# A change to a kernel

A Trainium2 kernel in raw Bass. Each change is traced through the code before it is run; then its result is given, and at the end why.

## The inputs

From the reference program:

~~~python
kernel_name = 'mk_gnn_preln_d2_gnn_r64_7be0e9'
~~~

The reference program's inputs, by name, type and shape:

~~~text
x: float32 [100000, 64]
src: int32 [50000]
dst: int32 [50000]
edge_attr_16: float32 [50000, 16]
L0_gnn_W_l: float32 [64, 384]
L0_gnn_W_r: float32 [64, 384]
L0_gnn_att: float32 [6, 64]
L0_gnn_bias: float32 [64]
L1_gnn_W: float32 [80, 64]
L1_gnn_b: float32 [64]
~~~

## The kernel

This version passes the check below. Parts that the changes do not touch are left out, as marked.

~~~python
import math
from contextlib import ExitStack
import concourse.bass as bass
from concourse import mybir
F32 = mybir.dt.float32
BF16 = mybir.dt.bfloat16
I32 = mybir.dt.int32
U32 = mybir.dt.uint32
ALU = mybir.AluOpType
ACT = mybir.ActivationFunctionType
AX = mybir.AxisListType
P = 128
EPS = 1e-5
BIG = 1e30
SELU_L = 1.0507009873554805
SELU_A = 1.6732632423543772
SELU_LA = SELU_L * SELU_A
LN_EXP_SET = 6
class Chain:
    def __init__(self, eng, sem):
        self.eng, self.sem, self.start, self.n = eng, sem, 0, 0
    def turn(self, i, per_loop):
        self.start, self.n, self.per_loop = self.base + i * per_loop, 0, per_loop
    def enter(self):
        self.base = self.start + self.n
    def leave(self, turns):
        assert self.n == self.per_loop, (self.n, self.per_loop)
        self.start, self.n = self.base + turns * self.per_loop, 0
    def mark(self, ins):
        ins.then_inc(self.sem, 1)
        self.n += 1
        return self.n
    def wait(self, n):
        self.eng.wait_ge(self.sem, self.start + n)
    def step(self, ins):
        self.wait(self.mark(ins))
def gnn_program(nc, x, src, dst, edge_attr, w_l, w_r, att, bias0, w1, bias1, out):
    N, D = x.shape
    E = src.shape[0]
    H = att.shape[0]
    EW = edge_attr.shape[1]
    KW = D + EW
    CT = 4
    PER = 2 * CT
    TURNS = -(-E // (P * PER))
    T = TURNS * PER
    FULL = E // T
    REST = E - FULL * T
    HD = H * D
    NZ = HD // P
    ROWS = 8
    BLOCK = 2 * ROWS * P
    LAST = N - BLOCK
    assert (TURNS - 1) * BLOCK < N <= TURNS * BLOCK and NZ == 3 and FULL == P - 1
    h1_table = nc.dram_tensor("h1_table", (N, D), F32).ap()
    stash = nc.dram_tensor("stash", (P, T, 3 * D), F32).ap()
    x1_edges = nc.dram_tensor("x1_edges", (P, T, D), F32).ap()
    h1_edges = nc.dram_tensor("h1_edges", (P, T, D), F32).ap()
    keep = ExitStack()
    last_row = [N - 1]
    def sb(name, shape, dt=F32, ctx=keep):
        return ctx.enter_context(nc.sbuf_tensor(name, shape, dt))
    def sem(name):
        return keep.enter_context(nc.semaphore(name))
    def exists(i, c):
        return not isinstance(i, int) or 0 <= 2 * i + c < 2 * TURNS
    def ago(i, c, k):
        return i + (c - k) // 2, (c - k) % 2
    def wait_from(eng, semaphore, value):
        if not isinstance(value, int) or value > 0:
            eng.wait_ge(semaphore, value)
    def r3(ap, f):
        return ap.rearrange("p (r f) -> p r f", f=f)
    with keep:
# ... lines 75 to 112 left out
        with ExitStack() as own:
            def tmp(name, shape, dt=F32):
                return sb(name, shape, dt, own)
# ... lines 116 to 122 left out
            bidf = tmp("bidf", [P, 2])
            before = tmp("before", [P, P])
            dg = tmp("dg", [P, 2, P])
            eq = tmp("eq", [P, P])
# ... lines 127 to 132 left out
            rows_ps = own.enter_context(nc.psum_tensor("rows_ps", [P, 2, P], F32))
# ... lines 134 to 139 left out
            def _(pool):
                nc.gpsimd.memset(src_i[:, :], 0).then_inc(zeroed, 1)
                nc.gpsimd.memset(dst_i[:, :], N).then_inc(zeroed, 1)
                for t in (att_blk[:, :, :], base_w[:, :], w1_blk[:, :]):
                    nc.gpsimd.memset(t, 0.0).then_inc(zeroed, 1)
                nc.gpsimd.memset(ident[:, :], 0.0).then_inc(pooled, 1)
                nc.gpsimd.memset(before[:, :], 1.0).then_inc(pooled, 1)
                pool.wait_ge(pooled, 2)
                nc.gpsimd.affine_select(out=ident[:, :], in_=ident[:, :], compare_op=ALU.not_equal, fill=1.0,
                                        base=0, pattern=[[-1, P]], channel_multiplier=1).then_inc(pooled, 1)
                nc.gpsimd.affine_select(out=before[:, :], in_=before[:, :], compare_op=ALU.is_gt, fill=0.0,
                                        base=0, pattern=[[-1, P]], channel_multiplier=1).then_inc(pooled, 1)
            @block.sync
# ... lines 153 to 158 left out
                def load(to, what):
                    sp.dma_start(to, what).then_inc(loaded_w, 16)
                    n_w[0] += 16
# ... lines 162 to 176 left out
            def _(pe):
                pe.wait_ge(diag, 1)
                nc.tensor.matmul(rows_ps[:, :, :], ones[:, :], dg[:, :, :], start=True, stop=True).then_inc(rowed, 1)
            @block.vector
            def _(dve):
# ... lines 182 to 216 left out
                for pen, k, row, own_node in ((pen_a, 0, row_a, a), (pen_a, 1, row_b, a),
# ... lines 218 to 220 left out
                    if pen is pen_a and k == 0:
                        do.step(v.tensor_tensor(same_aa[:, :], eq[:, :], ident[:, :], ALU.subtract))
                        do.step(v.tensor_tensor(eq[:, :], eq[:, :], before[:, :], ALU.mult))
                        do.step(v.tensor_reduce(cnt[:, 0:1], eq[:, :], AX.X, ALU.add))
                    if pen is pen_b and k == 0:
# ... lines 226 to 263 left out
        with ExitStack() as own:
            def tmp(name, shape, dt=F32):
                return sb(name, shape, dt, own)
            def pair(name, shape, dt=F32):
                return [tmp(f"{name}{c}", shape, dt) for c in range(2)]
            R2 = 2 * ROWS
            idx_c = pair("idx_c", [P, CT, 2], U32)
            xe = pair("xe", [P, CT, 2, D])
            xd = pair("xd", [P, ROWS, D])
            he = pair("he", [P, CT * 2 * D])
            hd = pair("hd", [P, ROWS * D])
            h1 = pair("h1", [P, ROWS * D])
            stats = pair("stats", [P, R2, 6])
            sumq = pair("sumq", [P, R2, 2])
            diff = pair("diff", [P, R2])
            var = pair("var", [P, R2])
            lnv = pair("lnv", [P, R2])
            rstd = pair("rstd", [P, R2])
            stats1 = pair("stats1", [P, ROWS, 6])
            sumq1 = pair("sumq1", [P, ROWS, 2])
            diff1 = pair("diff1", [P, ROWS])
            var1 = pair("var1", [P, ROWS])
            lnv1 = pair("lnv1", [P, ROWS])
            rstd1 = pair("rstd1", [P, ROWS])
            xc = [tmp(f"xc{k}", [P, ROWS, D]) for k in range(4)]
            heT = pair("heT", [P, CT * P])
            hdT = pair("hdT", [P, ROWS * D])
            relu_z = pair("relu_z", [P, 2 * NZ, CT * P])
            scoreT = pair("scoreT", [P, CT * P])
            gexp = pair("gexp", [P, ROWS * D])
            grelu = pair("grelu", [P, ROWS * D])
            x1 = pair("x1", [P, ROWS, D])
            res = pair("res", [P, ROWS * D])
            def ps(name, shape):
                return own.enter_context(nc.psum_tensor(name, shape, F32))
            tr_e = ps("tr_e", [P, CT * P])
            tr_d = ps("tr_d", [P, CT * P])
            z_ps = [ps(f"z_ps{k}", [P, CT * P]) for k in range(3)]
            sc_ps = ps("sc_ps", [P, CT * P])
            sel_ps = ps("sel_ps", [P, CT, 2 * H])
            mm_d = ps("mm_d", [P, ROWS * D])
            idx_ready, gathered, x_ready, x_stashed, h_stashed, h1_stored, out_stored = (
                [sem(f"{n}{c}") for c in range(2)] for n in
                ("idx_ready", "gathered", "x_ready", "x_stashed", "h_stashed", "h1_stored", "out_stored"))
            hd_tr, hd_T, mm_ready = (
                [sem(f"{n}{layer}") for layer in range(2)] for n in ("hd_transposed", "hdT_ready", "mm_ready"))
            (mm_read, var_ready, rstd_ready, h_ready, he_tr, he_T, z_ready, relu_ready, round_ready, scoreT_ready,
             sel_ready, scores_done, gat_act, x1_ready, var1_ready,
             rstd1_ready, h1_ready, res_ready, dve_step, act_step) = (sem(n) for n in (
                 "mm_read", "var_ready", "rstd_ready", "h_ready", "he_transposed", "heT_ready", "z_ready", "relu_ready",
                 "round_ready", "scoreT_ready", "sel_ready", "scores_done",
                 "gat_act", "x1_ready", "var1_ready", "rstd1_ready", "h1_ready",
                 "res_ready", "dve_step", "act_step"))
            block = own.enter_context(nc.Block())
            LASTI = TURNS - 1
            def kth(i, c):
                return 2 * i + (c + 1)
            def nodes(i):
                return LAST if isinstance(i, int) and i == LASTI else i * BLOCK
            def dense_rows(dram, i, c):
                return dram[bass.ds(nodes(i), BLOCK), :].rearrange("(p u) f -> p u f", u=2 * ROWS)[:, c * ROWS:(c + 1) * ROWS, :]
            @block.gpsimd
            def _(pool):
                last_row[0] = pool.to_reg(N - 1)
                def gathers(i, c):
                    pool.wait_ge(idx_ready[c], 16 * (i + 1))
                    pool.sem_inc(admitted, 1)
                    for j in range(CT):
                        for s in range(2):
                            nc.gpsimd.indirect_dma_start(
                                xe[c][:, j, s, :], None, x,
                                bass.IndirectOffsetOnAxis(ap=idx_c[c][:, j, s:s + 1], axis=0),
                                bounds_check=last_row[0], oob_is_err=False).then_inc(gathered[c], 16)
                for c in range(2):
                    gathers(0, c)
                with pool.Fori(1, TURNS) as i:
                    for c in range(2):
                        pool.wait_ge(h_ready, 2 * i + (c - 1))
                        pool.wait_ge(x_stashed[c], 16 * i)
                        gathers(i, c)
            @block.sync
            def _(sp):
                def load_idx(i, c):
                    sp.dma_start(idx_c[c][:, :, :], gather_idx[:, bass.ds(i * PER + CT * c, CT), :]).then_inc(idx_ready[c], 16)
                def load_x(i, c):
                    sp.dma_start(xd[c][:, :, :], dense_rows(x, i, c)).then_inc(x_ready[c], 16)
                def stashes(i, c):
                    sp.wait_ge(h_ready, kth(i, c))
                    sp.dma_start(stash[:, bass.ds(i * PER + CT * c, CT), 0:2 * D], r3(he[c][:, :], 2 * D)).then_inc(h_stashed[c], 16)
                    sp.dma_start(stash[:, bass.ds(i * PER + CT * c, CT), 2 * D:3 * D], xe[c][:, :, 1, :]).then_inc(x_stashed[c], 16)
                def store(i, c, ready, dram, rows, stored):
                    sp.wait_ge(ready, kth(i, c))
                    if isinstance(i, int) and i == LASTI:
                        for k in range(2):
                            sp.wait_ge(stored[k], 16 * LASTI)
                    sp.dma_start(dense_rows(dram, i, c), r3(rows[c][:, :], D)).then_inc(stored[c], 16)
                def turn(i):
                    for c in range(2):
                        j, d = ago(i, c, -3)
                        if exists(j, d):
                            wait_from(sp, gathered[d], 32 * CT * j)
                            load_idx(j, d)
                        if exists(*ago(i, c, 2)):
                            store(i - 1, c, res_ready, out, res, out_stored)
                        if exists(*ago(i, c, -2)):
                            sp.wait_ge(x1_ready, kth(i, c))
                            load_x(i + 1, c)
                        if exists(*ago(i, c, -1)):
                            stashes(*ago(i, c, -1))
                        if exists(*ago(i, c, 1)):
                            store(*ago(i, c, 1), h1_ready, h1_table, h1, h1_stored)
                for c in range(2):
                    load_idx(0, c)
                    load_x(0, c)
                wait_from(sp, gathered[0], 32 * CT)
                load_idx(1, 0)
                stashes(0, 0)
                turn(0)
                with sp.Fori(1, LASTI - 1) as i:
                    turn(i)
                turn(LASTI - 1)
                turn(LASTI)
                turn(TURNS)
                for c in range(2):
                    for s in (x_stashed, h_stashed, h1_stored, out_stored):
                        sp.wait_ge(s[c], 16 * TURNS)
            @block.tensor
            def _(pe):
                t = nc.tensor
                def transpose_e(i, c):
                    pe.wait_ge(h_ready, kth(i, c))
                    wait_from(pe, he_T, 2 * i + c)
                    for j in range(CT):
                        ins = t.transpose(tr_e[:, j * P:(j + 1) * P], he[c][:, j * P:(j + 1) * P], ident[:, :])
                    ins.then_inc(he_tr, 1)
                def before_this(i, c, layer, done):
                    if layer == 0:
                        wait_from(pe, done[1], 2 * i + (c - 2))
                    elif exists(*ago(i, c, -2)):
                        pe.wait_ge(done[0], 2 * i + (c + 3))
                    else:
                        pe.wait_ge(done[0], 2 * TURNS)
                def transpose_d(i, c, layer):
                    if layer == 0:
                        pe.wait_ge(h_ready, kth(i, c))
                    else:
                        pe.wait_ge(h1_ready, kth(i, c))
                    before_this(i, c, layer, hd_T)
                    h = (hd, h1)[layer][c]
                    for j in range(ROWS // 2):
                        ins = t.transpose(tr_d[:, j * P:(j + 1) * P], h[:, j * P:(j + 1) * P], ident[:, :])
                    ins.then_inc(hd_tr[layer], 1)
                def dense_mm(i, c, layer):
                    pe.wait_ge(hd_T[layer], kth(i, c))
                    before_this(i, c, layer, (mm_read, res_ready))
                    t.matmul(mm_d[:, :], ones16[:, :], bias_parts[:, layer, :], start=True, stop=False)
                    for j in range(ROWS // 2):
                        ins = t.matmul(mm_d[:, j * P:(j + 1) * P], hdT[c][:, j * P:(j + 1) * P],
                                       (mean_blk, w1_blk)[layer][:, :], start=False, stop=(j == ROWS // 2 - 1))
                    ins.then_inc(mm_ready[layer], 1)
                ORDER = [(0, 0), (0, 2), (1, 0), (1, 2), (0, 1), (1, 1)]
                def project(i, c, part):
                    if part == 0:
                        pe.wait_ge(he_T, kth(i, c))
                    for n in range(3 * part, 3 * part + 3):
                        kind, z = ORDER[n]
                        pe.wait_ge(relu_ready, 12 * i + 6 * c + n + 1)
                        t.matmul(z_ps[n % 3][:, :], (w_edge, w_self)[kind][:, z * P:(z + 1) * P], heT[c][:, :],
                                 start=True, stop=True).then_inc(z_ready, 1)
                def rounds(i, c):
                    pe.wait_ge(relu_ready, 12 * i + 6 * c + 6 + 3)
                    for g, (n, z) in enumerate(((0, 0), (1, 2), (2, 0), (3, 2))):
                        t.matmul(sc_ps[32 * g:32 * g + 32, :], att_blk[:, z, :], relu_z[c][:, n, :], start=True, stop=False)
                    t.matmul(sc_ps[0:32, :], att_blk[:, 1, :], relu_z[c][:, 4, :], start=False, stop=True)
                    t.matmul(sc_ps[32:64, :], lin_e[:, :], heT[c][:, :], start=False, stop=True)
                    t.matmul(sc_ps[64:96, :], att_blk[:, 1, :], relu_z[c][:, 5, :], start=False, stop=True)
                    t.matmul(sc_ps[96:128, :], lin_s[:, :], heT[c][:, :], start=False, stop=True).then_inc(round_ready, 1)
                def select_scores(i, c):
                    pe.wait_ge(scoreT_ready, kth(i, c))
                    wait_from(pe, scores_done, 2 * i + c)
                    for j in range(CT):
                        ins = t.matmul(sel_ps[:, j, :], scoreT[c][:, j * P:(j + 1) * P], select[:, :], start=True, stop=True)
                    ins.then_inc(sel_ready, 1)
                def turn(i):
                    for c in range(2):
                        now, previous, older = (exists(*ago(i, c, k)) for k in range(3))
                        if now:
                            transpose_d(i, c, 0)
                            transpose_e(i, c)
                        if previous:
                            rounds(*ago(i, c, 1))
                        if now:
                            project(i, c, 0)
                            dense_mm(i, c, 0)
                        if older:
                            transpose_d(i - 1, c, 1)
                        if now:
                            project(i, c, 1)
                        if previous:
                            select_scores(*ago(i, c, 1))
                        if older:
                            dense_mm(i - 1, c, 1)
                turn(0)
                with pe.Fori(1, TURNS) as i:
                    turn(i)
                turn(TURNS)
            @block.scalar
            def _(act):
                a = nc.scalar
                own_step = Chain(act, act_step)
                def rstds(i, c, layer):
                    v, l, r = ((var, lnv, rstd), (var1, lnv1, rstd1))[layer]
                    act.wait_ge((var_ready, var1_ready)[layer], kth(i, c))
                    n = own_step.mark(a.activation(l[c][:, :], v[c][:, :], ACT.Ln, bias=eps[:, :], scale=1.0 / D))
                    own_step.wait(n)
                    a.activation(r[c][:, :], l[c][:, :], ACT.Exp, scale=-0.5).then_inc((rstd_ready, rstd1_ready)[layer], 1)
                def copy_e(i, c):
                    act.wait_ge(he_tr, kth(i, c))
                    a.activation(heT[c][:, :], tr_e[:, :], ACT.Copy).then_inc(he_T, 1)
                def copy_d(i, c, layer):
                    act.wait_ge(hd_tr[layer], kth(i, c))
                    a.activation(hdT[c][:, :], tr_d[:, :], ACT.Copy).then_inc(hd_T[layer], 1)
                def relus(i, c, which):
                    for n in which:
                        act.wait_ge(z_ready, 12 * i + 6 * c + n + 1)
                        a.activation(relu_z[c][:, n, :], z_ps[n % 3][:, :], ACT.Relu, scale=0.8).then_inc(relu_ready, 1)
                def copy_scores(i, c):
                    act.wait_ge(round_ready, kth(i, c))
                    a.activation(scoreT[c][:, :], sc_ps[:, :], ACT.Copy).then_inc(scoreT_ready, 1)
                def selu_parts(i, c):
                    act.wait_ge(mm_ready[0], kth(i, c))
                    a.activation(grelu[c][:, :], mm_d[:, :], ACT.Relu, scale=SELU_L).then_inc(gat_act, 1)
                    a.activation(gexp[c][:, :], mm_d[:, :], ACT.Exp, bias=log_la[:, :]).then_inc(mm_read, 1)
                def turn(i):
                    for c in range(2):
                        now, previous, following = exists(i, c), exists(*ago(i, c, 1)), exists(*ago(i, c, -1))
                        if now:
                            copy_d(i, c, 0)
                            copy_e(i, c)
                        if previous:
                            copy_scores(*ago(i, c, 1))
                        if now:
                            relus(i, c, (0, 1, 2))
                            selu_parts(i, c)
                        if exists(*ago(i, c, 2)):
                            copy_d(i - 1, c, 1)
                        if now:
                            relus(i, c, (3, 4))
                        if following:
                            rstds(*ago(i, c, -1), 0)
                        if now:
                            relus(i, c, (5,))
                        if previous:
                            rstds(*ago(i, c, 1), 1)
                act.add_instruction(mybir.InstLoadActFuncSet(
                    name=nc.get_next_instruction_name(), act_func_set_id=LN_EXP_SET, ins=[], outs=[]))
                act.sem_inc(relu_ready, 3)
                rstds(0, 0, 0)
                turn(0)
                own_step.enter()
                with act.Fori(1, LASTI) as i:
                    own_step.turn(i - 1, 4)
                    turn(i)
                own_step.leave(LASTI - 1)
                turn(LASTI)
                turn(TURNS)
            @block.vector
            def _(dve):
                v = nc.vector
                do = Chain(dve, dve_step)
                def mid(ap):
                    return ap.unsqueeze(2).to_broadcast([P, ROWS, D])
                def centre(to, sq, rows):
                    return do.mark(v.scalar_tensor_tensor(to, mid(sq), -0.5, rows, ALU.mult, ALU.add))
                def scale(to, cen, r):
                    return v.scalar_tensor_tensor(to, cen, 0.0, mid(r), ALU.max, ALU.mult)
                def halves(st, sq, df):
                    do.wait(do.n)
                    nd = do.mark(v.tensor_tensor(df[:, :], st[:, :, 1], st[:, :, 4], ALU.subtract))
                    do.mark(v.tensor_tensor(sq[:, :, :], st[:, :, 1:3], st[:, :, 4:6], ALU.add))
                    return nd
                def between(nd, df, va):
                    do.wait(nd)
                    return do.mark(v.scalar_tensor_tensor(va[:, :], df[:, :], D / 4.0, df[:, :], ALU.mult, ALU.mult))
                def total(n, sq, va, signal):
                    do.wait(n)
                    v.tensor_tensor(va[:, :], va[:, :], sq[:, :, 1], ALU.add).then_inc(signal, 1)
                def dense_stats(i, c):
                    dve.wait_ge(x_ready[c], 16 * (i + 1))
                    for r in range(ROWS):
                        v.bn_stats(stats[c][:, r, :], xd[c][:, r, :])
                def edge_stats(i, c):
                    dve.wait_ge(gathered[c], 32 * CT * (i + 1))
                    for r in range(ROWS):
                        ins = v.bn_stats(stats[c][:, ROWS + r, :], xe[c][:, r // 2, r % 2, :])
                    do.mark(ins)
                    return halves(stats[c], sumq[c], diff[c])
                def norm_between(i, c, nd):
                    n = between(nd, diff[c], var[c])
                    wait_from(dve, h_ready, 2 * i + c)
                    do.wait(n - 1)
                    nx = centre(xc[0][:, :, :], sumq[c][:, 0:ROWS, 0], xd[c][:, :, :])
                    total(n, sumq[c], var[c], var_ready)
                    centre(xc[1][:, :, :], sumq[c][:, ROWS:R2, 0], xe[c][:, :, :, :].rearrange("p j s f -> p (j s) f"))
                    return nx
                def norm_dense(i, c, nx):
                    do.wait(nx)
                    dve.wait_ge(rstd_ready, kth(i, c))
                    scale(r3(hd[c][:, :], D), xc[0][:, :, :], rstd[c][:, 0:ROWS])
                def norm_edges(i, c, nx):
                    do.wait(nx + 1)
                    wait_from(dve, h_stashed[c], 16 * i)
                    scale(r3(he[c][:, :], D), xc[1][:, :, :], rstd[c][:, ROWS:R2]).then_inc(h_ready, 1)
                def residual(i, c):
                    dve.wait_ge(gat_act, kth(i, c))
                    return do.mark(v.scalar_tensor_tensor(xc[2][:, :, :], xd[c][:, :, :], -SELU_LA, r3(grelu[c][:, :], D), ALU.add, ALU.add))
                def add_selu(i, c, n):
                    do.wait(n)
                    dve.wait_ge(mm_read, kth(i, c))
                    wait_from(dve, res_ready, 2 * i + (c - 1))
                    v.scalar_tensor_tensor(x1[c][:, :, :], r3(gexp[c][:, :], D), SELU_LA, xc[2][:, :, :], ALU.min, ALU.add).then_inc(x1_ready, 1)
                def x1_stats(i, c):
                    dve.wait_ge(x1_ready, kth(i, c))
                    for r in range(ROWS):
                        ins = v.bn_stats(stats1[c][:, r, :], x1[c][:, r, :])
                    do.mark(ins)
                    return halves(stats1[c], sumq1[c], diff1[c])
                def norm1_between(i, c, nd):
                    n = between(nd, diff1[c], var1[c])
                    do.wait(nd + 1)
                    wait_from(dve, h1_ready, 2 * i + c)
                    centre(xc[3][:, :, :], sumq1[c][:, :, 0], x1[c][:, :, :])
                    total(n, sumq1[c], var1[c], var1_ready)
                def norm1_apply(i, c):
                    do.wait(do.n)
                    dve.wait_ge(rstd1_ready, kth(i, c))
                    wait_from(dve, h1_stored[c], 16 * i)
                    scale(r3(h1[c][:, :], D), xc[3][:, :, :], rstd1[c][:, :]).then_inc(h1_ready, 1)
                def keep_scores(i, c):
                    dve.wait_ge(sel_ready, kth(i, c))
                    v.tensor_copy(scores[:, :, bass.ds(i * PER + CT * c, CT)].rearrange("p g t -> p t g"), sel_ps[:, :, :]).then_inc(scores_done, 1)
                def dense_out(i, c):
                    dve.wait_ge(mm_ready[1], kth(i, c))
                    wait_from(dve, out_stored[c], 16 * i)
                    v.scalar_tensor_tensor(r3(res[c][:, :], D), r3(mm_d[:, :], D), 0.0, x1[c][:, :, :], ALU.max, ALU.add).then_inc(res_ready, 1)
                def turn(i):
                    for c in range(2):
                        now, previous, following = exists(i, c), exists(*ago(i, c, 1)), exists(*ago(i, c, -1))
                        before, after = ago(i, c, 1), ago(i, c, -1)
                        if following:
                            dense_stats(*after)
                            nd = edge_stats(*after)
                        if previous:
                            keep_scores(*before)
                        if following:
                            nx = norm_between(*after, nd)
                        if now:
                            n = residual(i, c)
                        if following:
                            norm_dense(*after, nx)
                        if exists(*ago(i, c, 2)):
                            dense_out(i - 1, c)
                        if now:
                            add_selu(i, c, n)
                        if following:
                            norm_edges(*after, nx)
                        if previous:
                            norm1_apply(*before)
                        if now:
                            norm1_between(i, c, x1_stats(i, c))
                dense_stats(0, 0)
                nx = norm_between(0, 0, edge_stats(0, 0))
                norm_dense(0, 0, nx)
                norm_edges(0, 0, nx)
                turn(0)
                do.enter()
                with dve.Fori(1, LASTI) as i:
                    do.turn(i - 1, 24)
                    turn(i)
                do.leave(LASTI - 1)
                turn(LASTI)
                turn(TURNS)
        with ExitStack() as own:
            def tmp(name, shape, dt=F32):
                return sb(name, shape, dt, own)
            HT = H * T
            pen_same = tmp("pen_same", [P, H, T])
            pen_next = tmp("pen_next", [P, H, T])
            one_same = tmp("one_same", [P, H, T])
            one_next = tmp("one_next", [P, H, T])
            pen_first = tmp("pen_first", [P, T])
            pen_last = tmp("pen_last", [P, T])
            top = tmp("top", [P, H, T])
            fwd = tmp("fwd", [P, H, T])
            bwd = tmp("bwd", [P, H, T])
            ends = tmp("ends", [P, 2, H])
            spread = tmp("spread", [P, 2 * H, P])
            cand = tmp("cand", [P, 2, H, P])
            best2 = tmp("best2", [P, 2, H])
            border_best = tmp("border_best", [P, 2, H])
            border_more = tmp("border_more", [P, 2, H])
            spread_ps = own.enter_context(nc.psum_tensor("spread_ps", [P, 4, 4, P], F32))
            sums_ps = own.enter_context(nc.psum_tensor("sums_ps", [P, 2, H], F32))
            step, spread_ready, rows_ready, shifted, exp_ready, ends_ready, sums_ready = (
                sem(n) for n in ("softmax_step", "spread_ready", "best_rows_ready", "shifted", "exp_ready",
                                 "ends_ready", "border_sums_ready"))
            block = own.enter_context(nc.Block())
            def flat(t):
                return t[:, :, :].rearrange("p h t -> p (h t)")
            def back(t):
                return flat(t)[:, ::-1]
            @block.tensor
            def _(pe):
                pe.wait_ge(spread_ready, 1)
                for k in range(3):
                    ins = nc.tensor.matmul(spread_ps[:, k, :, :], ones[:, :], spread[:, 4 * k:4 * k + 4, :], start=True, stop=True)
                ins.then_inc(rows_ready, 1)
                pe.wait_ge(ends_ready, 1)
                for k, (from_first, from_last) in enumerate(((same_aa, same_ba), (same_ab, same_bb))):
                    nc.tensor.matmul(sums_ps[:, k, :], from_first[:, :], ends[:, 0, :], start=True, stop=False)
                    ins = nc.tensor.matmul(sums_ps[:, k, :], from_last[:, :], ends[:, 1, :], start=False, stop=True)
                ins.then_inc(sums_ready, 1)
            @block.scalar
            def _(act):
                act.wait_ge(shifted, 1)
                nc.scalar.activation(scores[:, :, :], scores[:, :, :], ACT.Exp).then_inc(exp_ready, 1)
            @block.vector
            def _(dve):
                v = nc.vector
                do = Chain(dve, step)
                def heads(ap):
                    return ap.unsqueeze(1).to_broadcast([P, H, T])
                edge_s, self_s = scores[:, 0:H, :], scores[:, H:2 * H, :]
                v.tensor_scalar(pen_same[:, :, :], heads(masks[:, :, 0]), 1.0, BIG, ALU.subtract, ALU.mult)
                v.tensor_scalar(pen_next[:, :, :], heads(same_next[:, :]), 1.0, BIG, ALU.subtract, ALU.mult)
                v.tensor_copy(one_same[:, :, :], heads(masks[:, :, 0]))
                v.tensor_copy(one_next[:, :, :], heads(same_next[:, :]))
                v.tensor_scalar(pen_first[:, :], is_first[:, :], 1.0, BIG, ALU.subtract, ALU.mult)
                v.tensor_scalar(pen_last[:, :], is_last[:, :], 1.0, BIG, ALU.subtract, ALU.mult)
                do.step(v.tensor_tensor(top[:, :, :], edge_s, self_s, ALU.max))
                v.tensor_tensor_scan(flat(fwd), flat(pen_same), flat(top), -BIG, ALU.add, ALU.max)
                do.step(v.tensor_tensor_scan(back(bwd), back(pen_next), back(top), -BIG, ALU.add, ALU.max))
                v.tensor_copy(ends[:, 0, :], bwd[:, :, 0])
                do.step(v.tensor_copy(ends[:, 1, :], fwd[:, :, T - 1]))
                v.tensor_tensor(spread[:, :, :], ident[:, :].unsqueeze(1).to_broadcast([P, 2 * H, P]),
                                ends[:, :, :].rearrange("p k h -> p (k h)").unsqueeze(2).to_broadcast([P, 2 * H, P]),
                                ALU.mult).then_inc(spread_ready, 1)
                do.step(v.tensor_tensor(top[:, :, :], fwd[:, :, :], bwd[:, :, :], ALU.max))
                dve.wait_ge(rows_ready, 1)
                for k, pen in enumerate((pen_a, pen_b)):
                    for piece in range(2):
                        for h in range(H):
                            row = piece * H + h
                            ins = v.tensor_tensor(cand[:, piece, h, :], spread_ps[:, row // 4, row % 4, :], pen[:, piece, :], ALU.add)
                    do.step(ins)
                    do.step(v.tensor_reduce(best2[:, :, :], cand[:, :, :, :], AX.X, ALU.max))
                    do.step(v.tensor_tensor(border_best[:, k, :], best2[:, 0, :], best2[:, 1, :], ALU.max))
                for k, pen in enumerate((pen_first, pen_last)):
                    for h in range(H):
                        ins = v.scalar_tensor_tensor(top[:, h, :], pen[:, :], border_best[:, k, h:h + 1], top[:, h, :], ALU.add, ALU.max)
                    do.step(ins)
                v.tensor_tensor(edge_s, edge_s, top[:, :, :], ALU.subtract)
                v.tensor_tensor(self_s, self_s, top[:, :, :], ALU.subtract).then_inc(shifted, 1)
                dve.wait_ge(exp_ready, 1)
                v.tensor_tensor_scan(flat(fwd), flat(one_same), edge_s.rearrange("p h t -> p (h t)"), 0.0, ALU.mult, ALU.add)
                do.step(v.tensor_tensor_scan(back(bwd), back(one_next), edge_s.rearrange("p h t -> p (h t)")[:, ::-1], 0.0, ALU.mult, ALU.add))
                v.tensor_copy(ends[:, 0, :], bwd[:, :, 0])
                v.tensor_copy(ends[:, 1, :], fwd[:, :, T - 1]).then_inc(ends_ready, 1)
                do.step(v.tensor_tensor(top[:, :, :], fwd[:, :, :], bwd[:, :, :], ALU.add))
                do.step(v.tensor_tensor(top[:, :, :], top[:, :, :], edge_s, ALU.subtract))
                do.step(v.tensor_tensor(top[:, :, :], top[:, :, :], self_s, ALU.add))
                dve.wait_ge(sums_ready, 1)
                do.step(v.tensor_copy(border_more[:, :, :], sums_ps[:, :, :]))
                for k, mask in enumerate((is_first, is_last)):
                    for h in range(H):
                        ins = v.scalar_tensor_tensor(top[:, h, :], mask[:, :], border_more[:, k, h:h + 1], top[:, h, :], ALU.mult, ALU.add)
                    do.step(ins)
                do.step(v.tensor_scalar(top[:, :, :], top[:, :, :], 1e-16, None, ALU.add))
                do.step(v.reciprocal(top[:, :, :], top[:, :, :]))
                do.step(v.tensor_tensor(alpha[:, :, :].rearrange("p t h -> p h t"), edge_s, top[:, :, :], ALU.mult))
        with ExitStack() as own:
            def tmp(name, shape, dt=F32):
                return sb(name, shape, dt, own)
            def pair(name, shape, dt=F32):
                return [tmp(f"m_{name}{c}", shape, dt) for c in range(2)]
            hrow = pair("hrow", [P, CT, 3 * D])
            xrow = pair("xrow", [P, CT, D])
            idx_c = pair("idx", [P, CT], U32)
            mask_c = pair("mask", [P, CT, 2])
            hdiff = pair("hdiff", [P, CT, D])
            wdiff = pair("wdiff", [P, CT, H, D])
            parts = pair("parts", [P, (NZ + 1) * P])
            run = pair("run", [P, CT, D])
            gat = pair("gat", [P, CT, D])
            gexp = pair("gexp", [P, CT, D])
            grelu = pair("grelu", [P, CT, D])
            half = tmp("m_half", [P, CT, D])
            cen = tmp("m_cen", [P, CT, D])
            border = tmp("m_border", [P, 2, D])
            x1 = pair("x1", [P, CT, D])
            stats = pair("stats", [P, CT, 6])
            sumq = pair("sumq", [P, CT, 2])
            diff = pair("diff", [P, CT])
            sqd = pair("sqd", [P, CT])
            var = pair("var", [P, CT])
            lnv = pair("lnv", [P, CT])
            rstd = pair("rstd", [P, CT])
            h1 = pair("h1", [P, CT, D])
            tr = [own.enter_context(nc.psum_tensor(f"m_tr{k}", [P, (NZ + 1) * P], F32)) for k in range(2)]
            mm = [own.enter_context(nc.psum_tensor(f"m_mm{k}", [P, CT, 2, D], F32)) for k in range(2)]
            ext_ps = own.enter_context(nc.psum_tensor("m_ext", [P, 2, D], F32))
# ... lines 775 to 783 left out
            def kth(i, c):
                return 2 * i + (c + 1)
            def cols(i, c):
                return bass.ds(i * PER + CT * c, CT)
            def scatter(table, idx, rows_ap, done):
                nc.gpsimd.indirect_dma_start(table, bass.IndirectOffsetOnAxis(ap=idx, axis=0), rows_ap, None,
                                             bounds_check=last_row[0], oob_is_err=False).then_inc(done, 16)
            @block.gpsimd
            def _(pool):
# ... lines 793 to 813 left out
                def load_h(i, c):
                    sp.dma_start(hrow[c][:, :, 0:2 * D], stash[:, cols(i, c), 0:2 * D]).then_inc(hrow_ready[c], 16)
                def load_x(i, c):
                    sp.dma_start(xrow[c][:, :, :], stash[:, cols(i, c), 2 * D:3 * D]).then_inc(xrow_ready[c], 16)
                def load_idx(i, c):
                    sp.dma_start(idx_c[c][:, :], scatter_idx[:, cols(i, c)]).then_inc(sidx_ready[c], 16)
                def store_x1(i, c):
                    sp.wait_ge(x1_ready, kth(i, c))
                    sp.dma_start(x1_edges[:, cols(i, c), :], x1[c][:, :, :]).then_inc(x1_stored[c], 16)
                def store_h1(i, c):
                    sp.wait_ge(h1_ready, kth(i, c))
                    sp.dma_start(h1_edges[:, cols(i, c), :], h1[c][:, :, :]).then_inc(h1_stored[c], 16)
# ... lines 826 to 859 left out
                def transposes(i, n):
                    c, j = divmod(n, CT)
                    if j == 0:
                        pe.wait_ge(hrow_ready[c], 16 * (i + 1))
                        pe.wait_ge(wdiff_ready, kth(i, c))
                    wd = wdiff[c][:, j, :, :].rearrange("p h f -> p (h f)")
                    for z in range(NZ):
                        t.transpose(tr[n % 2][:, z * P:(z + 1) * P], wd[:, z * P:(z + 1) * P], ident[:, :])
                    t.transpose(tr[n % 2][:, NZ * P:], hrow[c][:, j, D:3 * D], ident[:, :]).then_inc(tr_ready, 1)
                def products(i, n):
                    c, j = divmod(n, CT)
                    pe.wait_ge(parts_ready, 8 * i + n + 1)
                    for z in range(NZ):
                        t.matmul(mm[c][:, j, 0, :], parts[n % 2][:, z * P:(z + 1) * P], w_msg[:, z, :],
                                 start=(z == 0), stop=(z == NZ - 1))
                    t.matmul(mm[c][:, j, 1, :], parts[n % 2][:, NZ * P:], base_w[:, :],
                             start=True, stop=True).then_inc(mm_ready, 1)
                pe.wait_ge(row_consts, 4)
                def turn(i, first=False):
                    for n in range(PER):
                        transposes(i, n)
                        if n:
                            products(i, n - 1)
                        elif not first:
                            products(i - 1, PER - 1)
# ... lines 885 to 900 left out
            def _(act):
                a = nc.scalar
                own_step = Chain(act, act_step)
                def copies(i, n):
                    act.wait_ge(tr_ready, 8 * i + n + 1)
                    a.activation(parts[n % 2][:, :], tr[n % 2][:, :], ACT.Copy).then_inc(parts_ready, 1)
                def selu_parts(i, c, k=CT):
                    act.wait_ge(gat_ready, kth(i, c))
                    a.activation(gexp[c][:, 0:k, :], gat[c][:, 0:k, :], ACT.Exp).then_inc(gat_act, 1)
                    a.activation(grelu[c][:, 0:k, :], gat[c][:, 0:k, :], ACT.Relu, scale=SELU_L).then_inc(gat_act, 1)
                def rstds(i, c, k=CT):
                    act.wait_ge(var_ready, kth(i, c))
                    own_step.step(a.activation(lnv[c][:, 0:k], var[c][:, 0:k], ACT.Ln, bias=eps[:, :], scale=1.0 / D))
                    a.activation(rstd[c][:, 0:k], lnv[c][:, 0:k], ACT.Exp, scale=-0.5).then_inc(rstd_ready, 1)
                def turn(i):
                    for c in range(2):
                        if exists(i, c):
                            copies(i, CT * c)
                        if exists(*ago(i, c, 2)):
                            rstds(*ago(i, c, 2))
                        if exists(i, c):
                            copies(i, CT * c + 1)
# ... lines 923 to 937 left out
                selu_parts(TURNS, 0, 2)
                rstds(TURNS, 0, 2)
            @block.vector
            def _(dve):
                v = nc.vector
                do = Chain(dve, dve_step)
                def mid(ap, k):
                    return ap.unsqueeze(2).to_broadcast([P, k, D])
                def weigh(i, c):
                    dve.wait_ge(hrow_ready[c], 16 * (i + 1))
                    n = do.mark(v.tensor_tensor(hdiff[c][:, :, :], hrow[c][:, :, 0:D], hrow[c][:, :, D:2 * D], ALU.subtract))
                    wait_from(dve, gat_ready, 2 * i + (c - 1))
                    do.mark(v.tensor_copy(mask_c[c][:, :, :], masks[:, cols(i, c), :]))
                    do.wait(n)
                    v.tensor_tensor(wdiff[c][:, :, :, :], hdiff[c][:, :, :].unsqueeze(2).to_broadcast([P, CT, H, D]),
                                    alpha[:, cols(i, c), :].unsqueeze(3).to_broadcast([P, CT, H, D]), ALU.mult).then_inc(wdiff_ready, 1)
                def running_sums(i, c):
                    do.wait(do.n)
                    dve.wait_ge(mm_ready, 8 * i + CT * (c + 1))
                    for j in range(CT):
                        before = run[c][:, j - 1, :] if j else run[1 - c][:, CT - 1, :]
                        if j:
                            do.wait(do.n - 1)
                        do.mark(v.scalar_tensor_tensor(run[c][:, j, :], before, mask_c[c][:, j, 0:1], mm[c][:, j, 0, :], ALU.mult, ALU.add))
                        if j:
                            do.wait(do.n - 1)
# ... lines 964 to 966 left out
                def selu_residual(i, c, x1_to, k=CT):
# ... lines 968 to 983 left out
                    st, sq, df, dd, va = stats[c][:, 0:k, :], sumq[c][:, 0:k, :], diff[c][:, 0:k], sqd[c][:, 0:k], var[c][:, 0:k]
                    nd = do.mark(v.tensor_tensor(df, st[:, :, 1], st[:, :, 4], ALU.subtract))
                    do.mark(v.tensor_tensor(sq, st[:, :, 1:3], st[:, :, 4:6], ALU.add))
                    do.wait(nd)
                    do.step(v.scalar_tensor_tensor(dd, df, D / 4.0, df, ALU.mult, ALU.mult))
                    v.tensor_tensor(va, dd, sq[:, :, 1], ALU.add).then_inc(var_ready, 1)
                def apply(i, c, x1_from, h1_to, k=CT):
                    wait_from(dve, h1_ready, 2 * i + c)
                    n = do.mark(v.scalar_tensor_tensor(cen[:, 0:k, :], mid(sumq[c][:, 0:k, 0], k), -0.5, x1_from, ALU.mult, ALU.add))
                    do.wait(n)
                    dve.wait_ge(rstd_ready, kth(i, c))
                    if k == CT:
                        wait_from(dve, scattered[c], 16 * CT * i)
                        wait_from(dve, h1_stored[c], 16 * i)
                    v.scalar_tensor_tensor(h1_to, cen[:, 0:k, :], 0.0, mid(rstd[c][:, 0:k], k), ALU.max, ALU.mult).then_inc(h1_ready, 1)
                def turn(i):
                    for c in range(2):
                        if exists(*ago(i, c, 1)):
                            running_sums(*ago(i, c, 1))
                        if exists(*ago(i, c, 2)):
                            apply(i - 1, c, x1[c][:, :, :], h1[c][:, :, :])
                        if exists(*ago(i, c, -1)):
                            weigh(*ago(i, c, -1))
                        if exists(*ago(i, c, 1)):
                            j, d = ago(i, c, 1)
                            selu_residual(j, d, x1[d][:, :, :])
# ... lines 1010 to 1025 left out
        with ExitStack() as own:
            def tmp(name, shape, dt=F32):
                return sb(name, shape, dt, own)
            def pair(name, shape, dt=F32):
                return [tmp(f"n_{name}{c}", shape, dt) for c in range(2)]
# ... lines 1031 to 1043 left out
            tr_g = [own.enter_context(nc.psum_tensor(f"n_trg{k}", [KW, CT * P], F32)) for k in range(2)]
            tr_h = [own.enter_context(nc.psum_tensor(f"n_trh{k}", [P, CT * D], F32)) for k in range(2)]
            mm = [own.enter_context(nc.psum_tensor(f"n_mm{k}", [P, 2, CT, D], F32)) for k in range(2)]
            ext_ps = own.enter_context(nc.psum_tensor("n_ext", [P, 2, D], F32))
# ... lines 1048 to 1057 left out
                def gathers(i, c):
                    pool.wait_ge(gidx_ready[c], 16 * (i + 1))
                    pool.sem_inc(admitted, 1)
                    for j in range(CT):
                        nc.gpsimd.indirect_dma_start(
                            grow[c][:, j, 0:D], None, h1_table,
                            bass.IndirectOffsetOnAxis(ap=gidx[c][:, j, 0:1], axis=0),
                            bounds_check=last_row[0], oob_is_err=False).then_inc(gathered[c], 16)
                def scatters(i, c):
                    pool.wait_ge(sidx_ready[c], 16 * (i + 1))
                    pool.wait_ge(res_ready, kth(i, c))
                    pool.sem_inc(admitted, 1)
                    for j in range(CT):
                        scatter(out, sidx[c][:, j:j + 1], res[c][:, j, :], scattered[c])
# ... lines 1072 to 1087 left out
            def _(sp):
                def load_gidx(i, c):
                    sp.dma_start(gidx[c][:, :, :], gather_idx[:, cols(i, c), :]).then_inc(gidx_ready[c], 16)
                def load_sidx(i, c):
                    sp.dma_start(sidx[c][:, :], scatter_idx[:, cols(i, c)]).then_inc(sidx_ready[c], 16)
                def load_attr(i, c):
                    sp.dma_start(grow[c][0:FULL, :, D:KW], ea_p[:, cols(i, c), :]).then_inc(attr_ready[c], 16)
                    lo = i * PER + CT * c
                    start = lo * 1 if isinstance(i, int) else lo
                    sp.dma_start(grow[c][FULL:P, :, D:KW],
                                 edge_attr[bass.ds(start + FULL * T, CT), :].rearrange("(p t) w -> p t w", p=1)).then_inc(attr_ready[c], 16)
                def load_rows(i, c):
                    sp.dma_start(r3(hrow[c][:, :], D), h1_edges[:, cols(i, c), :]).then_inc(rows_ready[c], 16)
                    sp.dma_start(xrow[c][:, :, :], x1_edges[:, cols(i, c), :]).then_inc(rows_ready[c], 16)
                REAL = REST // PER
                assert REST % PER == 0
                def load_attr_full(i, c):
                    sp.dma_start(grow[c][0:FULL, :, D:KW], ea_p[:, cols(i, c), :]).then_inc(attr_ready[c], 16)
# ... lines 1106 to 1128 left out
            def _(pe):
                t = nc.tensor
                def products_h(lhs, ps, pairs):
                    for j in range(pairs):
                        ins = t.matmul(ps[:, 1, 2 * j:2 * j + 2, :], lhs[:, j * P:(j + 1) * P], w1_blk[:, :], start=True, stop=True)
                    return ins
# ... lines 1135 to 1150 left out
                REAL = REST // PER
# ... lines 1152 to 1164 left out
            def _(act):
                a = nc.scalar
                with act.Fori(0, TURNS) as i:
                    for c in range(2):
                        act.wait_ge(tr_ready, kth(i, c))
                        act.wait_ge(mm_ready, 2 * i + c)
                        a.activation(growT[c][:, :], tr_g[c][:, :], ACT.Copy).then_inc(copied, 1)
                        a.activation(hrowT[c][:, :], tr_h[c][:, :], ACT.Copy).then_inc(copied, 1)
                act.wait_ge(tr_ready, 2 * TURNS + 1)
                act.wait_ge(mm_ready, 2 * TURNS)
                a.activation(hrowT[0][:, 0:P], tr_h[0][:, 0:P], ACT.Copy).then_inc(copied, 1)
            @block.vector
            def _(dve):
                v = nc.vector
                do = Chain(dve, dve_step)
                def close(pre_ap, sum_ap, h_ap, x_ap, res_ap, k):
                    dve.wait_ge(res_ready_now[0], res_ready_now[1])
                    v.tensor_tensor(pre_ap, sum_ap, h_ap, ALU.add).then_inc(sum_ready, 1)
                    dve.wait_ge(sum_ready, res_ready_now[1] + 1)
                    do.step(v.tensor_tensor(pre_ap, pre_ap, bias1_b[:, :].unsqueeze(1).to_broadcast([P, k, D]), ALU.add))
                    v.scalar_tensor_tensor(res_ap, pre_ap, 0.0, x_ap, ALU.max, ALU.add).then_inc(res_ready, 1)
# ... lines 1186 to 1188 left out
                with dve.Fori(0, TURNS) as i:
                    do.turn(i, 2 * (2 * CT + 2))
                    for c in range(2):
                        do.step(v.tensor_copy(mask_c[c][:, :, :], masks[:, cols(i, c), :]))
                        dve.wait_ge(mm_ready, kth(i, c))
                        for j in range(CT):
                            before = run[c][:, j - 1, :] if j else run[1 - c][:, CT - 1, :]
                            if j:
                                do.wait(do.n - 1)
                            do.mark(v.scalar_tensor_tensor(run[c][:, j, :], before, mask_c[c][:, j, 0:1], mm[c][:, 0, j, :], ALU.mult, ALU.add))
                            if j:
                                do.wait(do.n - 1)
# ... lines 1201 to 1213 left out
def kernel(x, src, dst, edge_attr_16, L0_gnn_W_l, L0_gnn_W_r, L0_gnn_att, L0_gnn_bias, L1_gnn_W, L1_gnn_b):
# ... lines 1215 to 1221 left out
    for name, a in named.items():
        a = np.ascontiguousarray(a)
        arrays[f"in_{name}"] = a
        args[name] = nc.dram_tensor(f"in_{name}", a.shape, mybir.dt.from_np(a.dtype), kind="ExternalInput").ap()
    out = nc.dram_tensor("out_x", tuple(x.shape), F32, kind="ExternalOutput").ap()
# ... lines 1227 to 1230 left out
~~~

## The check

Each version is built for the chip and then run in the instruction-level simulator with its race detector on. The run must end, and the outputs must be finite and agree with the reference within bounds. A version can fail by a data race, a semaphore race, a deadlock, NaN or inf, wrong values, a read of memory that it has not written, or a refusal by the build. The simulator fills memory that was never written with NaN and refuses most reads of bytes that still belong to an earlier tile.

## Change 1, to the kernel above

~~~diff
--- before.py
+++ after.py
@@ -403,6 +403,7 @@
                         pe.wait_ge(done[0], 2 * i + (c + 3))
                     else:
                         pe.wait_ge(done[0], 2 * TURNS)
+                        pe.wait_ge(done[1], 2 * i + c)
                 def transpose_d(i, c, layer):
                     if layer == 0:
                         pe.wait_ge(h_ready, kth(i, c))
@@ -504,6 +505,9 @@
                             copy_scores(*ago(i, c, 1))
                         if now:
                             relus(i, c, (0, 1, 2))
+                        if previous:
+                            rstds(*ago(i, c, 1), 1)
+                        if now:
                             selu_parts(i, c)
                         if exists(*ago(i, c, 2)):
                             copy_d(i - 1, c, 1)
@@ -513,8 +517,6 @@
                             rstds(*ago(i, c, -1), 0)
                         if now:
                             relus(i, c, (5,))
-                        if previous:
-                            rstds(*ago(i, c, 1), 1)
                 act.add_instruction(mybir.InstLoadActFuncSet(
                     name=nc.get_next_instruction_name(), act_func_set_id=LN_EXP_SET, ins=[], outs=[]))
                 act.sem_inc(relu_ready, 3)
@@ -612,24 +614,20 @@
                         before, after = ago(i, c, 1), ago(i, c, -1)
                         if following:
                             dense_stats(*after)
-                            nd = edge_stats(*after)
+                            nx = norm_between(*after, edge_stats(*after))
+                        if previous:
+                            norm1_apply(*before)
+                        if following:
+                            norm_dense(*after, nx)
+                            norm_edges(*after, nx)
+                        if now:
+                            n = residual(i, c)
                         if previous:
                             keep_scores(*before)
-                        if following:
-                            nx = norm_between(*after, nd)
-                        if now:
-                            n = residual(i, c)
-                        if following:
-                            norm_dense(*after, nx)
                         if exists(*ago(i, c, 2)):
                             dense_out(i - 1, c)
                         if now:
                             add_selu(i, c, n)
-                        if following:
-                            norm_edges(*after, nx)
-                        if previous:
-                            norm1_apply(*before)
-                        if now:
                             norm1_between(i, c, x1_stats(i, c))
                 dense_stats(0, 0)
                 nx = norm_between(0, 0, edge_stats(0, 0))
~~~

### Trace

1. Hunks, in order.
 - PE `before_this`: the last-blocks branch gains `pe.wait_ge(done[1], 2 * i + c)`; semaphores `hd_T[1]`, `res_ready`; banks `tr_d`, `mm_d`.
 - ACT `turn`: `rstds(*ago(i, c, 1), 1)` goes between `relus(0,1,2)` and `selu_parts`; `var1`, `lnv1`, `rstd1`, `rstd1_ready`.
 - ACT: its old place at the end goes.
 - DVE `turn`: `norm1_apply`, `norm_dense`, `norm_edges` move ahead of `residual`; `keep_scores` moves behind it; buffers `h1`, `hd`, `he`, `xc`, `scores`.

2. Number half-turns h = 2i+c. DVE now runs: stats and `norm_between`(h+1), `norm1_apply`(h-1), `norm_dense`/`norm_edges`(h+1), `residual`(h), `keep_scores`(h-1), `dense_out`(h-2), `add_selu`(h), `norm1_between`(h). Chain marks per half: 1+2+1+2, then 1, then 1+2+1+1, so 12, and 24 per turn as `do.turn(i - 1, 24)` demands. `between` still gets nd+2, so `do.wait(n - 1)` names the sum. ACT still marks two per half, four per turn.

3. Does the earlier `norm1_apply`(h-1) close a cycle? It needs `rstd1_ready`(h-1), which ACT gives after `copy_d(h,0)`, `copy_e(h)`, `copy_scores(h-1)` and three relus. Those need `h_ready`(h), given in DVE half h-1, and rounds(h-1), which need all relus of h-1. The last of those follows `rstds(h,0)`, whose `var_ready`(h) also comes from DVE half h-1. `var1_ready`(h-1) ends that half. No edge points forward.

4. Does `norm_dense`(h+1) before `residual`(h) hang? `rstd_ready`(h+1) follows `selu_parts(h)`, `copy_d(h-2,1)` and relus 3,4. `dense_mm(h,0)` wants `res_ready` ≥ h-2, that is `dense_out`(h-3), done in half h-1. `transpose_d(h-2,1)` wants `h1_ready` for h-2, also half h-1, and `hd_T[0]` ≥ h+1, from `copy_d(h,0)`. All are earlier than the waiting DVE point.

5. Are `hd` and `he` overwritten under PE? `norm_dense`(h+1) reuses the buffer of h-1. `rstd_ready`(h+1) lies behind `copy_d(h-1,0)` and `copy_e(h-1)` on ACT, which waited for the transposes; the Trainium skill calls the ScalarE queue strict FIFO. `h_stashed[c]` ≥ 16i guards the stash, issued by SP in its half h-2 after `x1_ready`(h-2).

6. Is `h1` overwritten while PE transposes it? `norm1_apply`(h-1) formerly followed `dense_out`(h-2). Its old reader is `transpose_d(h-3,1)`. `dense_out`(h-3), in half h-1, waited `mm_ready[1]` for h-3, which lies behind `hd_T[1]` and that transpose. `h1_stored` for h-3 comes from SP half h-2 and needs nothing later.

7. Was early `h_ready` holding back `mm_d`? At h=1, `dense_mm(1,0)` has no positive `res_ready` wait, and `h_ready`=2 now precedes `add_selu`(0). But `hd_T[0]` ≥ 2 comes from ACT's `copy_d(1,0)`, issued after both reads of `selu_parts(0)`; h=2 is the same. From h=3 on, `res_ready` ≥ h-2 covers `dense_out`(h-3), and `dense_mm(h-2,1)` waits `mm_read` ≥ h+1.

8. `tr_d`: `transpose_d(h+1,0)` waits `hd_T[1]` ≥ h-1, so `copy_d(h-2,1)` has read the bank. Layer 1 waits for `copy_d(h,0)`, behind earlier ACT copies.

9. Tail, T=TURNS. `h1_ready`=2T now arrives before `dense_out`(2T-2), so `hd_T[0]` ≥ 2T alone would let `transpose_d(2T-1,1)` hit `tr_d` early. The new wait asks `hd_T[1]` ≥ 2T-2, then 2T-1; `res_ready` likewise. The first value comes from half 2T-1, the second from `copy_d(2T-2,1)` or `dense_out`(2T-2), neither of which needs the waiting PE instruction. Each wait is met by exactly the preceding blocks.

10. `grelu` and `gexp`: `selu_parts(h)` lies behind `h_ready`(h), raised in DVE half h-1, after the readers of h-2 in half h-2. `x1`: `add_selu`(h) waits `res_ready` ≥ h-1, met by `dense_out`(h-2) just ahead. `xc[3]`: `h1_ready` ≥ h, already raised in this half. `xc[0]` and `xc[1]`: `h_ready` ≥ h+1 from the previous half.

11. `keep_scores`(h-1) needs `select_scores(h-1)`, which wants `scores_done` ≥ h-1, met in half h-1. Gathers need `h_ready` of block k-2, whose `xe` reads precede it, plus `x_stashed` and `idx_ready`. `load_x` still waits `x1_ready`, behind `residual`.

12. Nothing found fails. The riskiest access is the tail write of `tr_d` by `transpose_d(2T-1,1)`, closed by `pe.wait_ge(done[1], 2 * i + c)`. The omitted lines lie outside these turns. The forecast is a pass.

Verdict before the run: it passes the check (chance of passing: 88 in 100).

### Result

The version passed the check.

## Why change 1 passed

A near version failed with a data race:

~~~text
PsumBankConflict: PSUM bank conflict (core 0): PE WRITE(mm_d) and the earlier DVE READ(mm_d) both use PSUM bank 7, partitions 0-31, and nothing orders them: the earlier instruction is DVE instruction #4207 and engine PE is only synchronized with DVE instructions through #4205.
[cut]
~~~

From that version to this one:

~~~diff
--- before.py
+++ after.py
@@ -404,4 +404,5 @@
                     else:
                         pe.wait_ge(done[0], 2 * TURNS)
+                        pe.wait_ge(done[1], 2 * i + c)
                 def transpose_d(i, c, layer):
                     if layer == 0:
~~~

The place most easily broken is the last layer-1 write of `mm_d`. With T for `TURNS`, DVE half 2T now runs `norm1_apply` of block 2T-1, `keep_scores`, then `dense_out` of block 2T-2, which reads `mm_d`. So `h1_ready` reaches 2T before that read. `dense_mm` of 2T-1 waits for `hd_T[1]` ≥ 2T and `mm_read` ≥ 2T; neither covers the read. Before change 1, `norm1_apply` followed `dense_out`, so `h1_ready` covered it.

The added `pe.wait_ge(done[1], 2 * i + c)` is, for `mm_d`, `res_ready` ≥ 2T-1, raised by exactly that `dense_out`. The near version lacks only this line. Its message gives PE writing `mm_d`, DVE #4207 reading it, and ordering only through #4205; likely these are `dense_out` and `norm1_apply`, with `keep_scores` between them.

Block 2T-2 is already covered: `copy_d` of 2T-2 follows `rstds` of 2T-1, whose `var1_ready` comes after `dense_out` of 2T-3. Earlier blocks are covered by the `res_ready` wait of the layer-0 `dense_mm` before them on PE.

The deciding rule, in the message and the Trainium skill's PSUM page, is that two engines may not touch one bank and quadrant unordered.

On a chip. No chip run of this version is shown, and a pass in the simulator leaves that open.

The trace in hindsight. Step 9 decided it: it places `h1_ready`=2T before `dense_out`(2T-2) and counts both waits correctly. Its clause "would let `transpose_d(2T-1,1)` hit `tr_d` early" is false: PE has already issued `dense_mm` of 2T-2, which waits `pe.wait_ge(hd_T[layer], kth(i, c))`, that is `hd_T[1]` ≥ 2T-1, so `copy_d` of 2T-2 is done.

Step 12's "riskiest access is the tail write of `tr_d`" is false for the same reason; the exposed write was `mm_d`, which step 9 covers only by "`res_ready` likewise". The pass settles the deadlock questions of steps 3 and 4 in the simulator. No step rested on left-out lines.

To carry over. When a producer's signal is moved ahead of a PSUM read that it used to cover, check each later writer of that bank, above all the drain blocks whose usual waits drop out.
